# A change to a kernel

A Trainium2 kernel in Tile for eight cores. Each change is traced through the code before it is run; then its result is given, and at the end why.

## The inputs

From the reference program:

~~~python
kernel_name = 'mk_conv_seq_d1_conv_nchw512_5f3a53'
_drawn_inputs = setup_float32
def setup_float32(seed: int = 0):
    np.random.seed(seed)
    _w = jnp.asarray
    def _rec_inputs():
        import jax
        import jax.numpy as jnp
        _gk = jax.random.key(0)
        x = 7.22e-05 + 1 * jax.random.normal(jax.random.fold_in(_gk, 1), (16, 512, 32, 32), jnp.float32)
        return x
    x = _rec_inputs()
    def _L0_conv_setup():
        import jax, jax.numpy as jnp
        import numpy as np
        import math
        GROUPS = 32
        EPS = 1e-05
        NUM_HEADS = 8
        def group_norm(x, gamma, beta):
            B, C, T = x.shape
            xg = x.reshape(B, GROUPS, C // GROUPS, T)
            mean = xg.mean(axis=(2, 3), keepdims=True)
            var = xg.var(axis=(2, 3), keepdims=True)
            xn = (xg - mean) * jax.lax.rsqrt(var + EPS)
            return xn.reshape(B, C, T) * gamma[None, :, None] + beta[None, :, None]
        def qkv_attention(qkv, num_heads):
            B, C3, T = qkv.shape
            split = C3 // (3 * num_heads)
            q, k, v = jnp.split(qkv, 3, axis=1)
            scale = 1.0 / math.sqrt(math.sqrt(split))
            q = (q * scale).reshape(B * num_heads, split, T)
            k = (k * scale).reshape(B * num_heads, split, T)
            v = v.reshape(B * num_heads, split, T)
            w = jnp.einsum('bct,bcs->bts', q, k)
            w = jax.nn.softmax(w.astype(jnp.float32), axis=-1).astype(w.dtype)
            out = jnp.einsum('bts,bcs->bct', w, v)
            return out.reshape(B, -1, T)
        key = jax.random.key(0)
        ks = jax.random.split(key, 6)
        B, C, H, W = (16, 512, 32, 32)
        x = jax.random.normal(ks[0], (B, C, H, W), dtype=jnp.float32)
        gamma = jnp.ones((C,), jnp.float32)
        beta = jnp.zeros((C,), jnp.float32)
        w_qkv = jax.random.normal(ks[1], (3 * C, C), jnp.float32) * (1.0 / math.sqrt(C))
        b_qkv = jax.random.normal(ks[2], (3 * C,), jnp.float32) * 0.01
        w_proj = jax.random.normal(ks[3], (C, C), jnp.float32) * (1.0 / math.sqrt(C))
        b_proj = jax.random.normal(ks[4], (C,), jnp.float32) * 0.01
        return {'x': x, 'gamma': gamma, 'beta': beta, 'w_qkv': w_qkv, 'b_qkv': b_qkv, 'w_proj': w_proj, 'b_proj': b_proj}
    _L0_conv_all = _L0_conv_setup()
    _L0_conv_in = {k: v for k, v in _L0_conv_all.items() if k in ('gamma', 'beta', 'w_qkv', 'b_qkv', 'w_proj', 'b_proj', )}
    del _L0_conv_all
    return {
        "x": x,
        "L0_conv_gamma": _L0_conv_in["gamma"],
        "L0_conv_beta": _L0_conv_in["beta"],
        "L0_conv_w_qkv": _L0_conv_in["w_qkv"],
        "L0_conv_b_qkv": _L0_conv_in["b_qkv"],
        "L0_conv_w_proj": _L0_conv_in["w_proj"],
        "L0_conv_b_proj": _L0_conv_in["b_proj"],
    }
def setup_float32(seed=0):
    import zlib
    import numpy as np
    out = dict(_drawn_inputs(seed))
    spreads = {'L0_conv_gamma': (1.0, 0.2), 'L0_conv_beta': (0.0, 0.1)}
    factors = {'L0_conv_b_qkv': 5.983, 'L0_conv_b_proj': 6.11}
    for name, (base, spread) in spreads.items():
        noise = np.random.default_rng([zlib.crc32(name.encode()), seed]).standard_normal(out[name].shape)
        drawn = base * np.exp(spread * noise) if base else spread * noise
        out[name] = jnp.asarray(drawn.astype(out[name].dtype))
    for name, factor in factors.items():
        out[name] = (out[name] * factor).astype(out[name].dtype)
    return out
def setup_inputs():
    return {k: jnp.asarray(v).astype(jnp.bfloat16) for k, v in setup_float32(0).items()}
~~~

## The kernel

This version passes the check below.

~~~python
import concourse.bass as bass
from concourse import mybir
from concourse.libnrt import (
    PhysicalAddress,
    get_dma_mask_from_physical,
    logical_to_physical_core_id,
)
F32 = mybir.dt.float32
BF = mybir.dt.bfloat16
AF = mybir.ActivationFunctionType
ALU = mybir.AluOpType
ENG = mybir.EngineType
NCORES = 8
EPS = 1e-5
SAFE = 512.0
def input_shard_spec():
    return {}
def _rank0_route(arm):
    me = arm.logical % NCORES
    p0 = logical_to_physical_core_id(arm.logical - me, arm.node_id_4)
    return me, p0, PhysicalAddress.from_phys(p0).pnc
def _arrivals(arm, p0):
    total = 0
    for r in range(1, NCORES):
        src = logical_to_physical_core_id(arm.logical + r, arm.node_id_4)
        total += bin(get_dma_mask_from_physical(src, p0)).count("1")
    return total
def kernel(tc, ins, outs):
    nc = tc.nc
    x = ins["x"]
    gamma, beta = ins["L0_conv_gamma"], ins["L0_conv_beta"]
    w_qkv, b_qkv = ins["L0_conv_w_qkv"], ins["L0_conv_b_qkv"]
    w_proj, b_proj = ins["L0_conv_w_proj"], ins["L0_conv_b_proj"]
    out = outs[0]
    xv = x[:, :, :, :].rearrange("b (ct p) h w -> b ct p (h w)", p=128)
    outv = out[:, :, :, :].rearrange("(r b) c h w -> b r c (h w)", b=2)
    recv = [nc.dram_tensor(f"recv_{i}", [8, 128, no, 512], BF) for i, no in enumerate((4, 4, 2, 2))]
    with (
        tc.sbuf_pool(name="cst", bufs=1) as cst,
        tc.sbuf_pool(name="work", bufs=2) as work,
        tc.psum_pool(name="ps", bufs=2) as ps,
    ):
        recv += [cst.tile([128, 8, 1026], BF, name="recv4")]
        recv += [cst.tile([128, 8, 256], BF, name=f"recv{i}") for i in range(5, 9)]
        coll = tc.collective(
            replica_groups=[list(range(NCORES))],
            shared_outs=[r[:] for r in recv],
            sems=9,
        )
        body(tc, nc, x, out, coll, cst, work, ps, xv, outv, gamma, beta, w_qkv, b_qkv,
             w_proj, b_proj, recv)
def body(tc, nc, x, out, coll, cst, work, ps, xv, outv, gamma, beta, w_qkv, b_qkv,
         w_proj, b_proj, recv):
    ident = cst.tile([128, 128], BF, name="ident")
    nc.gpsimd.memset(ident[:], 0.0)
    nc.gpsimd.affine_select(
        out=ident[:], in_=ident[:], compare_op=ALU.not_equal, fill=1.0, base=0,
        pattern=[[-1, 128]], channel_multiplier=1)
    gmat = cst.tile([128, 8, 16], F32, name="gmat")
    nc.gpsimd.memset(gmat[:], 1.0 / 16.0)
    nc.gpsimd.affine_select(
        out=gmat[:], in_=gmat[:], compare_op=ALU.is_ge, fill=0.0, base=0,
        pattern=[[-16, 8], [0, 16]], channel_multiplier=1)
    nc.gpsimd.affine_select(
        out=gmat[:], in_=gmat[:], compare_op=ALU.is_ge, fill=0.0, base=15,
        pattern=[[16, 8], [0, 16]], channel_multiplier=-1)
    xn = [cst.tile([128, 4, 1024], BF, name=f"xn{b}") for b in range(2)]
    prow = cst.tile([24, 128], BF, name="prow")
    par = cst.tile([128, 24], F32, name="par")
    parb = cst.tile([128, 24], BF, name="parb")
    wT = cst.tile([128, 4, 1536], BF, name="wT")
    wpT = cst.tile([128, 4, 512], BF, name="wpT")
    nhalf = cst.tile([128, 4], F32, name="nhalf")
    nc.gpsimd.memset(nhalf[:], -0.5)
    pids = {e: e.partition_id() for e in (nc.sync, nc.scalar)}
    def load_x(b, ct, eng):
        eng.dma_start(out=xn[b][:, ct, :],
                      in_=xv[bass.ds(pids[eng] * 2 + b, 1), ct, :, :].rearrange("o p f -> (o p) f"))
    load_x(0, 0, nc.sync)
    load_x(0, 1, nc.scalar)
    load_x(0, 2, nc.sync)
    load_x(0, 3, nc.scalar)
    for o in (512, 0, 1024):
        nc.sync.dma_start_transpose(out=wT[:, :, o:o + 512], in_=w_qkv[o:o + 512, :])
    nc.gpsimd.dma_start(out=prow[0:4, :], in_=gamma[:].rearrange("(k p) -> k p", p=128))
    nc.gpsimd.dma_start(out=prow[4:8, :], in_=beta[:].rearrange("(k p) -> k p", p=128))
    nc.gpsimd.dma_start(out=prow[8:20, :], in_=b_qkv[:].rearrange("(k p) -> k p", p=128))
    nc.gpsimd.dma_start(out=prow[20:24, :], in_=b_proj[:].rearrange("(k p) -> k p", p=128))
    for ct in range(4):
        load_x(1, ct, nc.sync)
    nc.sync.dma_start_transpose(out=wpT[:], in_=w_proj[:, :])
    vT = [cst.tile([128, 8, 8, 65], BF, name=f"vT{b}") for b in range(2)]
    for b in range(2):
        nc.gpsimd.memset(vT[b][:, :, :, 64:65], 1.0)
    def mm_tile(shape=(128, 512), dt=F32):
        return ps.tile(list(shape), dt, name="f", bufs=2)
    scr = cst.tile([128, 1024], BF, name="scr")
    gst = [dict(
        st=cst.tile([128, 4, 2, 6], F32, name=f"bnst{b}"),
        mv=cst.tile([128, 4, 2], F32, name=f"mv{b}"),
        sq=cst.tile([128, 4], F32, name=f"sq{b}"),
        sa=cst.tile([128, 4], F32, name=f"sa{b}"),
        sb=cst.tile([128, 4], F32, name=f"sb{b}"),
    ) for b in range(2)]
    def gn_aggr(b, ct):
        t = gst[b]
        nc.vector.bn_aggr(t["mv"][:, ct, :], t["st"][:, ct, :, :].rearrange("p a b -> p (a b)"))
    def gn_stats(b, ct, halves=(0, 1), agg=True):
        for h in halves:
            nc.vector.bn_stats(gst[b]["st"][:, ct, h, :], xn[b][:, ct, h * 512:(h + 1) * 512])
        if agg and 1 in halves:
            gn_aggr(b, ct)
    def gn_sq(b, *sls):
        t = gst[b]
        for sl in sls:
            nc.vector.tensor_tensor(t["sq"][:, sl], t["mv"][:, sl, 0], t["mv"][:, sl, 0], ALU.mult)
        for sl in sls:
            nc.vector.tensor_tensor(t["mv"][:, sl, 1], t["mv"][:, sl, 1], t["sq"][:, sl], ALU.add)
    def gn_stats_act(b, ct, m):
        nc.scalar.activation(scr[:], xn[b][:, ct, :], (AF.Identity, AF.Square)[m],
                             scale=(1.0 / 1024, 1.0 / 32)[m], accum_out=gst[b]["mv"][:, ct, m:m + 1])
    def gn_coef(b):
        t = gst[b]
        mv, sq, sa, sb = t["mv"], t["sq"], t["sa"], t["sb"]
        gp = ps.tile([128, 4, 2], F32, name="f", bufs=2)
        nc.tensor.matmul(gp[:].rearrange("p a b -> p (a b)"), gmat[:].rearrange("p a b -> p (a b)"),
                         mv[:].rearrange("p a b -> p (a b)"), start=True, stop=True)
        nc.scalar.activation(sq[:], gp[:, :, 0], AF.Square)
        nc.vector.scalar_tensor_tensor(sa[:], gp[:, :, 1], EPS, sq[:], ALU.add, ALU.subtract)
        nc.vector.tensor_copy(sb[:], gp[:, :, 0])
        nc.gpsimd.tensor_tensor(sa[:], sa[:], nhalf[:], ALU.pow)
    def gn_coef2(b):
        t = gst[b]
        sa, sb = t["sa"], t["sb"]
        nc.vector.tensor_tensor(sb[:], sb[:], par[:, 0:4], ALU.mult)
        nc.vector.tensor_tensor(sb[:], sb[:], sa[:], ALU.mult)
        nc.vector.tensor_tensor(sa[:], sa[:], par[:, 0:4], ALU.mult)
        nc.vector.tensor_tensor(sb[:], par[:, 4:8], sb[:], ALU.subtract)
    def gn_apply(eng, b, ct, sl):
        t = gst[b]
        v = xn[b][:, ct, sl]
        if eng is nc.scalar:
            eng.activation(v, v, AF.Identity, scale=t["sa"][:, ct:ct + 1], bias=t["sb"][:, ct:ct + 1])
        else:
            eng.tensor_scalar(v, v, t["sa"][:, ct:ct + 1], t["sb"][:, ct:ct + 1], ALU.mult, ALU.add)
    q_t = {(b, p): None for b in range(2) for p in range(4)}
    k_t = dict(q_t)
    def qk_chunk(b, p, which, half):
        d = (q_t, k_t)[which]
        if d[b, p] is None:
            d[b, p] = work.tile([128, 1024], BF, name=f"{'qk'[which]}{p}", bufs=1)
        ot = which * 4 + p
        pt = mm_tile()
        for i, ct in enumerate((0, 1, 3, 2)):
            nc.tensor.matmul(pt[:], wT[:, ct, ot * 128:(ot + 1) * 128],
                             xn[b][:, ct, half * 512:(half + 1) * 512],
                             start=i == 0, stop=i == 3)
        nc.vector.tensor_scalar(d[b, p][:, half * 512:(half + 1) * 512], pt[:],
                                par[:, 8 + ot:9 + ot], None, ALU.add)
    I16 = mybir.dt.int16
    kab, mqs = {}, {}
    def mq_item(b, p, half):
        if half == 0:
            mqs[b, p] = work.tile([128, 3], F32, name="mq", bufs=3)
        nc.vector.tensor_reduce(mqs[b, p][:, half:half + 1], q_t[b, p][:, half * 512:(half + 1) * 512],
                                mybir.AxisListType.X, ALU.max, apply_absolute_value=True)
    def ka_item(b, p):
        kab[b, p] = work.tile([128, 1024], BF, name="kab", bufs=2)
        nc.vector.tensor_scalar(kab[b, p][:].bitcast(I16), k_t[b, p][:].bitcast(I16), 0x7FFF, None,
                                ALU.bitwise_and)
    def ck_item(b, p):
        m, i = mqs[b, p], 4 * b + p
        nc.vector.tensor_tensor(m[:, 2:3], m[:, 0:1], m[:, 1:2], ALU.max)
        mm = work.tile([128, 2], BF, name="mqm", bufs=3)
        nc.vector.tensor_scalar(mm[:], hmask[:], m[:, 2:3], None, ALU.mult)
        bp = ps.tile([128, 8, 2], F32, name="f", bufs=2)
        for s in range(8):
            nc.tensor.matmul(bp[:, s, :], kab[b, p][:, s * 128:(s + 1) * 128], mm[:], start=True, stop=True)
        nc.vector.tensor_reduce(m[:, 0:1], bp[:].rearrange("p a b -> p (a b)"), mybir.AxisListType.X, ALU.max)
        nc.vector.tensor_scalar(sc[:, i:i + 1], m[:, 0:1], SAFE, 0.125, ALU.is_le, ALU.mult)
    def flag_item():
        fl = work.tile([128, 1], F32, name="fl", bufs=1)
        nc.vector.tensor_reduce(fl[:], sc[:], mybir.AxisListType.X, ALU.min)
        nc.vector.tensor_scalar(stage_t[3][:, 1024:1025], fl[:], 0.1, None, ALU.is_ge)
    def v_chunk(b, tt):
        pt = mm_tile()
        for ct in range(4):
            nc.tensor.matmul(pt[:], xn[b][:, ct, tt * 128:(tt + 1) * 128],
                             wT[:, ct, 1024:1536], start=ct == 0, stop=ct == 3)
        nc.vector.tensor_copy(vT[b][:, tt, :, 0:64], pt[:].rearrange("p (h d) -> p h d", h=8))
    blocks = [(0, 0, 512), (0, 512, 512), (1, 0, 512), (1, 512, 256), (1, 768, 256)]
    units = [(k, p) for k in range(5) for p in range(4)]
    steps, first, last = [], [], []
    for u, (k, p) in enumerate(units):
        first.append(len(steps))
        steps += [(u, i) for i in range(8 if blocks[k][2] == 512 else 4)]
        last.append(len(steps) - 1)
    pT, hsb, hT = {}, {}, {}
    stage_t = [cst.tile([128, 4 * w + 2 * (k == 3)], BF, name=f"stage{k}") for k, (_, _, w) in enumerate(blocks)]
    stage = [t[:, 0:4 * w].rearrange("p (o t) -> p o t", o=4) for t, (_, _, w) in zip(stage_t, blocks)]
    nc.gpsimd.memset(stage_t[3][:, 1024:1026], 1.0)
    nc.gpsimd.memset(recv[4][:, :, 1024:1026], 1.0)
    ones = cst.tile([128, 1], F32, name="ones")
    nc.gpsimd.memset(ones[:], 1.0)
    sc = cst.tile([128, 8], F32, name="sc")
    hmask = cst.tile([128, 2], F32, name="hmask")
    nc.gpsimd.memset(hmask[:], 0.0)
    nc.gpsimd.memset(hmask[0:64, 0:1], 1.0)
    nc.gpsimd.memset(hmask[64:128, 1:2], 1.0)
    bpc = cst.tile([128, 4], F32, name="bpc")
    def ptv(u):
        w = blocks[units[u][0]][2]
        return pT[u][:].rearrange("p (s h t) -> p s h t", s=8, h=2)if w == 512 else \
            pT[u][:, 0:4096].rearrange("p (s h t) -> p s h t", s=8, h=2)
    def qk_step(u, i, sp=None):
        k, p = units[u]
        b, t0, w = blocks[k]
        n = 512 // w
        if i == 0:
            pT[u] = work.tile([128, 8192], BF, name="pT", bufs=3)
        if sp is None:
            sp = ps.tile([128, 2, 512], F32, name="s", bufs=3)
        for j in range(n):
            s = i * n + j
            for h in range(2):
                nc.tensor.matmul(sp[:, h, j * w:(j + 1) * w],
                                 k_t[b, p][64 * h:64 * h + 64, s * 128:(s + 1) * 128],
                                 q_t[b, p][64 * h:64 * h + 64, t0:t0 + w],
                                 start=True, stop=True)
        return lambda: nc.scalar.activation(
            ptv(u)[:, i * n:(i + 1) * n, :, :],
            sp[:].rearrange("p h (j t) -> p j h t", j=n), AF.Exp,
            scale=sc[:, 4 * b + p:4 * b + p + 1])
    def av_mm(pt, u, a, h, tt, s, start, stop):
        k, p = units[u]
        nc.tensor.matmul(pt[:, a, h, :], ptv(u)[:, s, h, tt * 128:(tt + 1) * 128],
                         vT[blocks[k][0]][:, s, 2 * p + h, :], start=start, stop=stop)
    def av_norm(pt, u, t2):
        rc = work.tile([128, 2, 2], F32, name="rc", bufs=4)
        nc.vector.reciprocal(rc[:], pt[:, :, :, 64])
        nc.vector.tensor_tensor(hsb[u][:, 2 * t2:2 * t2 + 2, :, :], pt[:, :, :, 0:64],
                                rc[:].unsqueeze(3).to_broadcast([128, 2, 2, 64]), ALU.mult)
    def av_tile(u, t2):
        if t2 == 0:
            hsb[u] = work.tile([128, 4, 2, 64], BF, name="hsb", bufs=3)
        return ps.tile([128, 2, 2, 65], F32, name="f", bufs=2)
    def av_item(u, t2):
        pt = av_tile(u, t2)
        for a in range(2):
            for h in range(2):
                for s in range(8):
                    av_mm(pt, u, a, h, 2 * t2 + a, s, s == 0, s == 7)
        av_norm(pt, u, t2)
    def tr_item(u):
        k, p = units[u]
        n = blocks[k][2] // 128
        pt = mm_tile((128, n, 128), BF)
        for tt in range(n):
            nc.tensor.transpose(pt[:, tt, :], hsb[u][:, tt, :, :].rearrange("p a b -> p (a b)"), ident[:])
        if k not in hT:
            hT[k] = work.tile([128, 4, 512], BF, name="hT", bufs=2)
        nc.vector.tensor_copy(hT[k][:, p, 0:n * 128], pt[:].rearrange("p a b -> p (a b)"))
    def proj_mm(pt, k, ot, p, **kw):
        nc.tensor.matmul(pt, wpT[:, p, ot * 128:(ot + 1) * 128], hT[k][:, p, 0:blocks[k][2]], **kw)
    def proj_chunk(k, ot):
        b, t0, w = blocks[k]
        pt = mm_tile((128, w))
        for p in range(4):
            proj_mm(pt[:], k, ot, p, start=p == 0, stop=p == 3)
        nc.vector.scalar_tensor_tensor(stage[k][:, ot, :], pt[:], bpc[:, ot:ot + 1],
                                       xn[b][:, ot, t0:t0 + w], ALU.add, ALU.add)
    def bias_item():
        pt = mm_tile((128, 4))
        for ot in range(4):
            for p in range(4):
                nc.tensor.matmul(pt[:, ot:ot + 1], wpT[:, p, ot * 128:(ot + 1) * 128],
                                 parb[:, 16 + p:17 + p], start=p == 0, stop=p == 3)
        nc.vector.tensor_tensor(bpc[:], pt[:], par[:, 20:24], ALU.add)
    pieces = [(0, 0, 4), (1, 0, 4), (2, 0, 2), (2, 2, 2), (3, 0, 4)] + [(4, ot, 1) for ot in range(4)]
    def send(piece):
        k, o0, no = pieces[piece]
        b, t0, w = blocks[k]
        own = stage[k][:, o0:o0 + no, :]
        src = stage_t[3][:] if k == 3 else stage[k][:, o0, :] if k == 4 else own
        ov = outv[b]
        buf = recv[piece]
        sem = cc.sems[piece]
        for arm in tc.SwitchCoreId([ENG.Pool, ENG.SP]):
            me, p0, pnc = _rank0_route(arm)
            if me:
                cc.remote_dma(buf[me] if k < 3 else buf[:, me, :], src, remote_sem=sem, pid=pnc,
                              routing_id=arm.pa.rid,
                              dma_engine_mask=get_dma_mask_from_physical(arm.pa.phys, p0))
            else:
                if piece == 0:
                    cc.wait_entry_barrier(synchronizes=[r[:] for r in recv])
                nc.sync.dma_start(
                    out=ov[0, o0 * 128:(o0 + no) * 128, t0:t0 + w].rearrange("(o p) t -> p o t", p=128),
                    in_=own)
                cc.wait_inc(sem, _arrivals(arm, p0), acquire=[buf[:]])
                for i in range(no):
                    o = ov[1:8, (o0 + i) * 128:(o0 + i + 1) * 128, t0:t0 + w]
                    if k < 3:
                        nc.sync.dma_start(out=o, in_=buf[1:8, :, i, :])
                    else:
                        nc.sync.dma_start(out=o.rearrange("r p t -> p r t"), in_=buf[:, 1:8, i * w:(i + 1) * w])
    def exact():
        ov = out[:, :, :, :].rearrange("b (ot p) h w -> b p ot (h w)", p=128)
        with tc.For_i(0, 2 * NCORES, 1) as bb:
            for ct in range(4):
                nc.sync.dma_start(out=xn[0][:, ct, :],
                                  in_=xv[bass.ds(bb, 1), ct, :, :].rearrange("o p f -> (o p) f"))
            for ct in range(4):
                gn_stats(0, ct)
            gn_sq(0, slice(0, 4))
            gn_coef(0)
            gn_coef2(0)
            for ct in range(4):
                gn_apply(nc.vector, 0, ct, slice(0, 1024))
            for d in (q_t, k_t):
                for p in range(4):
                    d[0, p] = None
            for p in range(4):
                for which in range(2):
                    for half in range(2):
                        qk_chunk(0, p, which, half)
            for tt in range(8):
                v_chunk(0, tt)
            for tb in range(2):
                ht = work.tile([128, 4, 512], BF, name="hT", bufs=2)
                for p in range(4):
                    hs = work.tile([128, 4, 2, 64], BF, name="hsb", bufs=3)
                    for tt in range(4):
                        for h in range(2):
                            rows = slice(64 * h, 64 * h + 64)
                            t0 = tb * 512 + tt * 128
                            sp = ps.tile([128, 1024], F32, name="s", bufs=3)
                            for j in range(2):
                                nc.tensor.matmul(sp[:, j * 512:(j + 1) * 512], q_t[0, p][rows, t0:t0 + 128],
                                                 k_t[0, p][rows, j * 512:(j + 1) * 512], start=True, stop=True)
                            mx = work.tile([128, 2], F32, name="mx", bufs=2)
                            nc.vector.tensor_reduce(mx[:, 0:1], sp[:], mybir.AxisListType.X, ALU.max)
                            nc.vector.tensor_scalar(mx[:, 1:2], mx[:, 0:1], -0.125, None, ALU.mult)
                            pe = work.tile([128, 8, 128], BF, name="pe", bufs=2)
                            nc.scalar.activation(pe[:].rearrange("p s f -> p (s f)"), sp[:], AF.Exp,
                                                 scale=0.125, bias=mx[:, 1:2])
                            tq = ps.tile([128, 8, 128], BF, name="f", bufs=2)
                            for s in range(8):
                                nc.tensor.transpose(tq[:, s, :], pe[:, s, :], ident[:])
                            pt = work.tile([128, 8, 128], BF, name="pt", bufs=2)
                            nc.vector.tensor_copy(pt[:], tq[:])
                            o = ps.tile([128, 65], F32, name="f", bufs=2)
                            for s in range(8):
                                nc.tensor.matmul(o[:], pt[:, s, :], vT[0][:, s, 2 * p + h, :],
                                                 start=s == 0, stop=s == 7)
                            rc = work.tile([128, 1], F32, name="rx", bufs=2)
                            nc.vector.reciprocal(rc[:], o[:, 64:65])
                            nc.vector.tensor_scalar(hs[:, tt, h, :], o[:, 0:64], rc[:], None, ALU.mult)
                    tq = mm_tile((128, 4, 128), BF)
                    for tt in range(4):
                        nc.tensor.transpose(tq[:, tt, :], hs[:, tt, :, :].rearrange("p a b -> p (a b)"), ident[:])
                    nc.vector.tensor_copy(ht[:, p, :], tq[:].rearrange("p a b -> p (a b)"))
                for ot in range(4):
                    pt = mm_tile()
                    for p in range(4):
                        nc.tensor.matmul(pt[:], wpT[:, p, ot * 128:(ot + 1) * 128], ht[:, p, :],
                                         start=p == 0, stop=p == 3)
                    nc.vector.scalar_tensor_tensor(stage[tb][:, ot, :], pt[:], bpc[:, ot:ot + 1],
                                                   xn[0][:, ot, tb * 512:(tb + 1) * 512], ALU.add, ALU.add)
                nc.sync.dma_start(
                    out=ov[bass.ds(bb, 1), :, :, tb * 512:(tb + 1) * 512].rearrange("o p c t -> (o p) c t"),
                    in_=stage[tb][:])
    items, byname = [], {}
    def item(name, cost, dve, fn, *args, ready=0, dl=126, preds=(), exp=None):
        it = dict(name=name, cost=cost, dve=dve, run=lambda: fn(*args), ready=ready, dl=dl,
                  preds=[byname[q] for q in preds if q in byname], exp=exp, done=None)
        items.append(it)
        byname[name] = it
    MM = 1052
    def guard_items(b, p):
        for h in range(2):
            item(("mq", b, p, h), 0, 560, mq_item, b, p, h, preds=[("qk", b, p, 0, h)])
        item(("ka", b, p), 0, 310, ka_item, b, p, preds=[("qk", b, p, 1, 0), ("qk", b, p, 1, 1)])
        item(("ck", b, p), 8 * 33, 250, ck_item, b, p, dl=first[8 * b + p] - 1,
             preds=[("mq", b, p, 0), ("mq", b, p, 1), ("ka", b, p)])
    for tt in range(8):
        item(("v", 0, tt), MM, 600, v_chunk, 0, tt)
    for p in range(4):
        for w, h in ((1, 0), (0, 0), (1, 1), (0, 1)):
            if p == 0:
                continue
            need = first[p] + (4 if w == 1 and h == 1 else 0) if (w, h) != (0, 1) else first[4 + p]
            item(("qk", 0, p, w, h), MM, 660, qk_chunk, 0, p, w, h, dl=first[p] - 4)
        if p:
            guard_items(0, p)
    for ct in (2, 3):
        for h in range(2):
            item(("st", ct, h), 0, 650, gn_stats, 1, ct, (h,), ready=8 + 8 * (ct - 2) + 4 * h)
    item("sq", 0, 80, gn_sq, 1, slice(2, 4), preds=[("st", ct, h) for ct in (2, 3) for h in range(2)])
    for ct in range(2):
        for m in range(2):
            item(("sta", ct, m), 0, 0, gn_stats_act, 1, ct, m, ready=6 + 6 * ct + 3 * m)
    item("coef", 430, 500, gn_coef, 1, preds=["sq"] + [("sta", ct, m) for ct in range(2) for m in range(2)], dl=24)
    item("coef2", 0, 300, gn_coef2, 1, preds=["coef"])
    for ct in range(4):
        item(("ap", ct), 0, 0, gn_apply, nc.gpsimd, 1, ct, slice(0, 1024), preds=["coef2"])
    aps = [("ap", ct) for ct in range(4)]
    for tt in range(8):
        item(("v", 1, tt), MM, 600, v_chunk, 1, tt, preds=aps, ready=36)
    for p in range(4):
        for w, h in ((1, 0), (0, 0), (1, 1), (0, 1)):
            need = first[8 + p] + (4 if w == 1 and h == 1 else 0) if (w, h) != (0, 1) else first[12 + p]
            item(("qk", 1, p, w, h), MM, 660, qk_chunk, 1, p, w, h, dl=first[8 + p] - 4,
                 ready=last[4 + p] + 1, preds=aps)
        guard_items(1, p)
    item("flag", 0, 200, flag_item, preds=[("ck", b, p) for b in range(2) for p in range(4)], dl=110)
    item("bias", 300, 100, bias_item, ready=20, dl=40)
    nlast = len(units) - 1
    for u, (k, p) in enumerate(units[:-1]):
        n = blocks[k][2] // 256
        b = blocks[k][0]
        lim = first[u + 3] if u + 3 <= nlast else 124 if u + 3 == nlast + 1 else 999
        if p == 3:
            pd = {0: 56, 1: 80, 3: last[15] + 6}.get(k, last[u] + 12)
            lim = min(lim, last[u] + (6 if k > 1 else 8))
        for t2 in range(n):
            item(("av", u, t2), 1060, 450, av_item, u, t2, exp=last[u], dl=lim,
                 preds=[("v", b, tt) for tt in range(8)])
        item(("tr", u), 66 * 2 * n, 165 * n, tr_item, u, preds=[("av", u, t2) for t2 in range(n)],
             dl=lim + (1 if p == 3 else 2))
        if p == 3:
            for ot in range(4):
                item(("pj", k, ot), MM * n // 2, 330 * n, proj_chunk, k, ot,
                     preds=["bias"] + [("tr", u - q) for q in range(4)], dl=pd + ot)
            for i, (kk, o0, no) in enumerate(pieces):
                if kk == k:
                    item(("send", i), 0, 0, send, i, preds=[("pj", k, o0 + j) for j in range(no)] + ["flag"] * (k == 3),
                         dl=pd + o0 + no)
    for it in reversed(items):
        for q in it["preds"]:
            q["dl"] = min(q["dl"], it["dl"] - 1)
    junk = cst.tile([128, 512], BF, name="junk")
    def warm(n):
        jp = ps.tile([128, 512], F32, name="s", bufs=3)
        for _ in range(n):
            nc.tensor.matmul(jp[:], junk[:, 0:128], junk[:], start=True, stop=True)
    ck = dict(pe=0.0, act=0.0, dve=0.0, f=0)
    fbank, sbank, expd = [0.0, 0.0], [0.0, 0.0, 0.0], {}
    def emit(it):
        for q in it["preds"]:
            if q["done"] is None:
                emit(q)
        it["run"]()
        items.remove(it)
        if it["name"][0] == "sta":
            ck["act"] = max(ck["act"], ck["pe"]) + 1050
        if it["cost"] == 0:
            ck["dve"] = max(ck["dve"], ck["pe"]) + it["dve"] if it["dve"] else ck["dve"]
        else:
            i = ck["f"]
            ck["f"] ^= 1
            ck["pe"] = max(ck["pe"], fbank[i], max([q["done"] for q in it["preds"]], default=0)) + it["cost"]
            ck["dve"] = max(ck["dve"], ck["pe"] + 200) + it["dve"]
            fbank[i] = ck["dve"] + 60
        it["done"] = max(ck["dve"] + 60, ck["pe"] + {"ap": 9000, "coef": 1800, "sta": 3000}.get(
            it["name"] if isinstance(it["name"], str) else it["name"][0], 0))
    def emit_steps(g, n):
        ex = []
        ck["pe"] += 109
        for j in range(n):
            ck["pe"] = max(ck["pe"], sbank[(g + j) % 3]) + 263
            ck["act"] = max(ck["act"], ck["pe"] + 200) + 910
            sbank[(g + j) % 3] = ck["act"] + 60
            expd[g + j] = ck["act"] + 60
            ex.append(qk_step(*steps[g + j]))
        ck["pe"] += 109
        for e in ex:
            e()
    def BURST(g):
        return 3 if g < 112 else 2
    def ok(it, g):
        return it["ready"] <= g and all(q["done"] is not None and q["done"] <= ck["pe"] for q in it["preds"]) \
            and (it["exp"] is None or expd.get(it["exp"], 1e18) <= ck["pe"])
    def rate(g):
        best, c = 0.0, 0.0
        for it in sorted(items, key=lambda it: it["dl"]):
            if it["dl"] < 200:
                c += it["cost"]
                best = max(best, c / max(1, it["dl"] - g))
        return best
    cc = None
    with tc.manual_schedule(engines={ENG.PE, ENG.Activation, ENG.DVE}):
        nc.vector.memset(junk[:], 0.0)
        nc.vector.memset(gst[0]["sq"][:], 0.0)
        nc.scalar.activation(scr[:, 0:1], junk[:, 0:1], AF.Exp)
        warm(23)
        gn_stats_act(0, 2, 0)
        gn_stats_act(0, 2, 1)
        for ct in (0, 1, 3):
            gn_stats(0, ct, agg=False)
        for ct in (0, 1, 3):
            gn_aggr(0, ct)
        gn_sq(0, slice(0, 2), slice(3, 4))
        gn_coef(0)
        pp = ps.tile([128, 24], BF, name="s", bufs=3)
        nc.tensor.transpose(pp[:], prow[:], ident[0:24, 0:24])
        nc.vector.tensor_copy(par[:], pp[:])
        gn_coef2(0)
        warm(10)
        for h, ct, e in ((0, 0, nc.vector), (0, 3, nc.scalar), (0, 1, nc.vector), (0, 2, nc.vector),
                         (1, 3, nc.scalar), (1, 0, nc.vector), (1, 2, nc.scalar), (1, 1, nc.vector)):
            gn_apply(e, 0, ct, slice(h * 512, h * 512 + 512))
        nc.vector.tensor_copy(parb[:], par[:])
        qk_chunk(0, 0, 1, 0)
        qk_chunk(0, 0, 0, 0)
        mq_item(0, 0, 0)
        qk_chunk(0, 0, 1, 1)
        ka_item(0, 0)
        qk_chunk(0, 0, 0, 1)
        mq_item(0, 0, 1)
        for tt in range(2):
            byname["v", 0, tt]["done"] = 0.0
            items.remove(byname["v", 0, tt])
            v_chunk(0, tt)
        byname["ck", 0, 0] = dict(done=0.0)
        ck_item(0, 0)
        emit_steps(0, 2)
        with coll as cc:
            g, carry, end = 2, 0.0, first[nlast]
            while g < end:
                n = min(BURST(g), end - g)
                quota = carry + n * rate(g)
                emit_steps(g, n)
                g += n
                for it in sorted(items, key=lambda it: it["dl"]):
                    if it["done"] is None and it["dl"] < g:
                        quota -= it["cost"]
                        emit(it)
                while True:
                    c = [it for it in items if ok(it, g)]
                    if not c:
                        break
                    it = min(c, key=lambda it: (it["cost"] > 0, it["dl"]))
                    wait = max([sbank[(g + j) % 3] - ck["pe"] - 372 * j for j in range(BURST(g))])
                    fw = fbank[ck["f"]] - ck["pe"] if it["cost"] else 0
                    if it["cost"] and (it["cost"] / 2 > quota and wait < 150 or
                                       fw > 200 and wait < fw and it["dl"] > g + 1):
                        break
                    quota -= it["cost"]
                    emit(it)
                carry = min(max(quota, -1000), 1000)
            k, u = 4, nlast
            b, t0, w = blocks[k]
            acc = [None, None]
            def acc_mm(e, p):
                if p == 0:
                    acc[e] = ps.tile([128, 2, 256], F32, name="s", bufs=3)
                for j in range(2):
                    if p == 0:
                        nc.tensor.matmul(acc[e][:, j, :], ident[:], xn[b][:, 2 * e + j, t0:t0 + w],
                                         start=j == 0, stop=False)
                    proj_mm(acc[e][:, j, :], k, 2 * e + j, p, start=False, stop=p == 3 and j == 1)
            def av_last(pt, ss):
                for s in ss:
                    for a in range(2):
                        for h in range(2):
                            av_mm(pt, u, a, h, a, s, s + a + h == 0, s + a + h == 9)
            for i in range(2):
                qk_step(u, i)()
            rest = sorted([it for it in items if it["name"] != ("av", u - 1, 0) and it["name"] != ("tr", u - 1)],
                          key=lambda it: it["dl"])
            for it in rest:
                if it["done"] is None:
                    emit(it)
            qk_step(u, 2)()
            qk_step(u, 3)()
            emit(byname["av", u - 1, 0])
            for p in range(2):
                acc_mm(0, p)
            pt = av_tile(u, 0)
            av_last(pt, range(4))
            for p in range(2):
                acc_mm(1, p)
            emit(byname["tr", u - 1])
            av_last(pt, range(4, 8))
            for e in range(2):
                acc_mm(e, 2)
            av_norm(pt, u, 0)
            tr_item(u)
            for e in range(2):
                acc_mm(e, 3)
            for j in range(2):
                nc.vector.tensor_scalar(stage[k][:, j, :], acc[0][:, j, :], bpc[:, j:j + 1], None, ALU.add)
                nc.scalar.activation(stage[k][:, j + 2, :], acc[1][:, j, :], AF.Identity,
                                     bias=bpc[:, j + 2:j + 3])
            for ot in (0, 2, 1, 3):
                send(5 + ot)
            cnt = cst.tile([128, 1], F32, name="cnt")
            tot = cst.tile([1, 1], mybir.dt.int32, name="tot")
            nc.vector.tensor_reduce(cnt[:], recv[4][:, :, 1024], mybir.AxisListType.X, ALU.add)
            nc.vector.tensor_tensor(cnt[:], cnt[:], stage_t[3][:, 1024:1025], ALU.add)
            tp = ps.tile([1, 1], F32, name="f", bufs=2)
            nc.tensor.matmul(tp[:], cnt[:], ones[:], start=True, stop=True)
            nc.vector.tensor_copy(tot[:], tp[:])
    safe = nc.values_load(tot[0:1, 0:1], min_val=0, max_val=9 * 128,
                          skip_runtime_bounds_check_because="a sum of 9 * 128 zeros and ones")
    with tc.If(safe < 9 * 128):
        exact()
~~~

## The check

Each version is built for the chip and then run in the instruction-level simulator with its race detector on. The run must end, and the outputs must be finite and agree with the reference within bounds. A version can fail by a data race, a semaphore race, a deadlock, NaN or inf, wrong values, a read of memory that it has not written, or a refusal by the build. The simulator fills memory that was never written with NaN and refuses most reads of bytes that still belong to an earlier tile. Tile gives a tile its slot at its first write; tiles of one tag take their slots in the order in which the code first writes them, while other ready work may be reordered; a deadlock over slots is found when the kernel is built. The race detector takes semaphore waits and drains, with what follows from them, as order. Queue order serves between TensorE's matmuls and transposes, except in the row-tile case below; on another engine it does not order a compute instruction's write after an earlier compute instruction's read, whatever the distance. It also counts as data races, when nothing orders them, two engines on one PSUM bank and 32-partition quadrant, reads included; two matmuls from different row tiles of one tiling mode into one bank and quadrant; and two Pool instructions in which different Q7 cores both read or both write the same 16 partitions, the cores being counted from each operand's start partition. A wait on an engine's compute instruction covers its earlier compute instructions. Most reads of SBUF or PSUM bytes last written under another tensor's name are refused, padding included.

## Change 1, to the kernel above

~~~diff
--- before.py
+++ after.py
@@ -12,7 +12,7 @@
 ENG = mybir.EngineType
 NCORES = 8
 EPS = 1e-5
-SAFE = 512.0
+SAFE = 64.0
 def input_shard_spec():
     return {}
 def _rank0_route(arm):
@@ -68,6 +68,7 @@
     prow = cst.tile([24, 128], BF, name="prow")
     par = cst.tile([128, 24], F32, name="par")
     parb = cst.tile([128, 24], BF, name="parb")
+    parq = cst.tile([128, 4], F32, name="parq")
     wT = cst.tile([128, 4, 1536], BF, name="wT")
     wpT = cst.tile([128, 4, 512], BF, name="wpT")
     nhalf = cst.tile([128, 4], F32, name="nhalf")
@@ -145,43 +146,54 @@
             eng.tensor_scalar(v, v, t["sa"][:, ct:ct + 1], t["sb"][:, ct:ct + 1], ALU.mult, ALU.add)
     q_t = {(b, p): None for b in range(2) for p in range(4)}
     k_t = dict(q_t)
-    def qk_chunk(b, p, which, half):
+    I16 = mybir.dt.int16
+    kmx, qab = {}, {}
+    def qk_chunk(b, p, which, half, act=False):
         d = (q_t, k_t)[which]
         if d[b, p] is None:
             d[b, p] = work.tile([128, 1024], BF, name=f"{'qk'[which]}{p}", bufs=1)
         ot = which * 4 + p
+        sl = slice(half * 512, (half + 1) * 512)
         pt = mm_tile()
         for i, ct in enumerate((0, 1, 3, 2)):
-            nc.tensor.matmul(pt[:], wT[:, ct, ot * 128:(ot + 1) * 128],
-                             xn[b][:, ct, half * 512:(half + 1) * 512],
+            nc.tensor.matmul(pt[:], wT[:, ct, ot * 128:(ot + 1) * 128], xn[b][:, ct, sl],
                              start=i == 0, stop=i == 3)
-        nc.vector.tensor_scalar(d[b, p][:, half * 512:(half + 1) * 512], pt[:],
-                                par[:, 8 + ot:9 + ot], None, ALU.add)
-    I16 = mybir.dt.int16
-    kab, mqs = {}, {}
-    def mq_item(b, p, half):
+        if act:
+            nc.scalar.activation(d[b, p][:, sl], pt[:], AF.Identity, scale=1.0 if which else 0.125,
+                                 bias=par[:, 8 + ot:9 + ot] if which else parq[:, p:p + 1])
+        else:
+            nc.vector.tensor_scalar(d[b, p][:, sl], pt[:], par[:, 8 + ot:9 + ot],
+                                    None if which else 0.125, ALU.add, *(() if which else (ALU.mult,)))
+    def kmax(b, p, half):
         if half == 0:
-            mqs[b, p] = work.tile([128, 3], F32, name="mq", bufs=3)
-        nc.vector.tensor_reduce(mqs[b, p][:, half:half + 1], q_t[b, p][:, half * 512:(half + 1) * 512],
+            kmx[b, p] = (work.tile([128, 2], F32, name="km", bufs=3), work.tile([128, 2], BF, name="km0", bufs=3),
+                         work.tile([128, 2], BF, name="km1", bufs=3))
+        m, m0, m1 = kmx[b, p]
+        nc.vector.tensor_reduce(m[:, half:half + 1], k_t[b, p][:, half * 512:(half + 1) * 512],
                                 mybir.AxisListType.X, ALU.max, apply_absolute_value=True)
-    def ka_item(b, p):
-        kab[b, p] = work.tile([128, 1024], BF, name="kab", bufs=2)
-        nc.vector.tensor_scalar(kab[b, p][:].bitcast(I16), k_t[b, p][:].bitcast(I16), 0x7FFF, None,
+        if half == 0:
+            nc.vector.tensor_scalar(m0[:], hmask[:], m[:, 0:1], None, ALU.mult)
+        else:
+            nc.vector.scalar_tensor_tensor(m1[:], hmask[:], m[:, 1:2], m0[:], ALU.mult, ALU.max)
+    def qabs(b, p, half):
+        qab[b, p, half] = work.tile([128, 512], BF, name="qab", bufs=4)
+        nc.vector.tensor_scalar(qab[b, p, half][:].bitcast(I16),
+                                q_t[b, p][:, half * 512:(half + 1) * 512].bitcast(I16), 0x7FFF, None,
                                 ALU.bitwise_and)
-    def ck_item(b, p):
-        m, i = mqs[b, p], 4 * b + p
-        nc.vector.tensor_tensor(m[:, 2:3], m[:, 0:1], m[:, 1:2], ALU.max)
-        mm = work.tile([128, 2], BF, name="mqm", bufs=3)
-        nc.vector.tensor_scalar(mm[:], hmask[:], m[:, 2:3], None, ALU.mult)
-        bp = ps.tile([128, 8, 2], F32, name="f", bufs=2)
-        for s in range(8):
-            nc.tensor.matmul(bp[:, s, :], kab[b, p][:, s * 128:(s + 1) * 128], mm[:], start=True, stop=True)
-        nc.vector.tensor_reduce(m[:, 0:1], bp[:].rearrange("p a b -> p (a b)"), mybir.AxisListType.X, ALU.max)
-        nc.vector.tensor_scalar(sc[:, i:i + 1], m[:, 0:1], SAFE, 0.125, ALU.is_le, ALU.mult)
+    def ck_item(b, p, half):
+        i = 8 * b + 2 * p + half
+        bp = ps.tile([128, 4, 2], F32, name="f", bufs=2)
+        for s in range(4):
+            nc.tensor.matmul(bp[:, s, :], qab[b, p, half][:, s * 128:(s + 1) * 128], kmx[b, p][2][:],
+                             start=True, stop=True)
+        mx = work.tile([128, 1], F32, name="mxb", bufs=3)
+        nc.vector.tensor_reduce(mx[:], bp[:].rearrange("p a b -> p (a b)"), mybir.AxisListType.X, ALU.max)
+        nc.vector.tensor_scalar(sc[:, i:i + 1], mx[:], SAFE, None, ALU.is_le)
+    def chunk(b, p, which, half):
+        qk_chunk(b, p, which, half)
+        (kmax if which else qabs)(b, p, half)
     def flag_item():
-        fl = work.tile([128, 1], F32, name="fl", bufs=1)
-        nc.vector.tensor_reduce(fl[:], sc[:], mybir.AxisListType.X, ALU.min)
-        nc.vector.tensor_scalar(stage_t[3][:, 1024:1025], fl[:], 0.1, None, ALU.is_ge)
+        nc.vector.tensor_reduce(stage_t[3][:, 1024:1025], sc[:], mybir.AxisListType.X, ALU.min)
     def v_chunk(b, tt):
         pt = mm_tile()
         for ct in range(4):
@@ -202,7 +214,7 @@
     nc.gpsimd.memset(recv[4][:, :, 1024:1026], 1.0)
     ones = cst.tile([128, 1], F32, name="ones")
     nc.gpsimd.memset(ones[:], 1.0)
-    sc = cst.tile([128, 8], F32, name="sc")
+    sc = cst.tile([128, 16], F32, name="sc")
     hmask = cst.tile([128, 2], F32, name="hmask")
     nc.gpsimd.memset(hmask[:], 0.0)
     nc.gpsimd.memset(hmask[0:64, 0:1], 1.0)
@@ -230,7 +242,7 @@
         return lambda: nc.scalar.activation(
             ptv(u)[:, i * n:(i + 1) * n, :, :],
             sp[:].rearrange("p h (j t) -> p j h t", j=n), AF.Exp,
-            scale=sc[:, 4 * b + p:4 * b + p + 1])
+            scale=sc[:, 8 * b + 2 * p + t0 // 512:][:, 0:1])
     def av_mm(pt, u, a, h, tt, s, start, stop):
         k, p = units[u]
         nc.tensor.matmul(pt[:, a, h, :], ptv(u)[:, s, h, tt * 128:(tt + 1) * 128],
@@ -340,10 +352,10 @@
                                                  k_t[0, p][rows, j * 512:(j + 1) * 512], start=True, stop=True)
                             mx = work.tile([128, 2], F32, name="mx", bufs=2)
                             nc.vector.tensor_reduce(mx[:, 0:1], sp[:], mybir.AxisListType.X, ALU.max)
-                            nc.vector.tensor_scalar(mx[:, 1:2], mx[:, 0:1], -0.125, None, ALU.mult)
+                            nc.vector.tensor_scalar(mx[:, 1:2], mx[:, 0:1], -1.0, None, ALU.mult)
                             pe = work.tile([128, 8, 128], BF, name="pe", bufs=2)
                             nc.scalar.activation(pe[:].rearrange("p s f -> p (s f)"), sp[:], AF.Exp,
-                                                 scale=0.125, bias=mx[:, 1:2])
+                                                 bias=mx[:, 1:2])
                             tq = ps.tile([128, 8, 128], BF, name="f", bufs=2)
                             for s in range(8):
                                 nc.tensor.transpose(tq[:, s, :], pe[:, s, :], ident[:])
@@ -371,28 +383,24 @@
                     out=ov[bass.ds(bb, 1), :, :, tb * 512:(tb + 1) * 512].rearrange("o p c t -> (o p) c t"),
                     in_=stage[tb][:])
     items, byname = [], {}
-    def item(name, cost, dve, fn, *args, ready=0, dl=126, preds=(), exp=None):
+    def item(name, cost, dve, fn, *args, ready=0, dl=126, preds=(), exp=None, post=0):
         it = dict(name=name, cost=cost, dve=dve, run=lambda: fn(*args), ready=ready, dl=dl,
-                  preds=[byname[q] for q in preds if q in byname], exp=exp, done=None)
+                  preds=[byname[q] for q in preds if q in byname], exp=exp, post=post, done=None)
         items.append(it)
         byname[name] = it
     MM = 1052
-    def guard_items(b, p):
-        for h in range(2):
-            item(("mq", b, p, h), 0, 560, mq_item, b, p, h, preds=[("qk", b, p, 0, h)])
-        item(("ka", b, p), 0, 310, ka_item, b, p, preds=[("qk", b, p, 1, 0), ("qk", b, p, 1, 1)])
-        item(("ck", b, p), 8 * 33, 250, ck_item, b, p, dl=first[8 * b + p] - 1,
-             preds=[("mq", b, p, 0), ("mq", b, p, 1), ("ka", b, p)])
+    def qk_items(b, p, ready=0, preds=()):
+        for w, h in ((1, 0), (1, 1), (0, 0), (0, 1)):
+            u = 8 * b + p + 4 * (w == 0 and h == 1)
+            item(("qk", b, p, w, h), MM, 660, chunk, b, p, w, h, dl=first[u] - 4, ready=ready, preds=preds,
+                 post=(170, 710)[w])
+            if w == 0:
+                item(("ck", b, p, h), 120, 150, ck_item, b, p, h, dl=first[u] - 1,
+                     preds=[("qk", b, p, 0, h), ("qk", b, p, 1, 0), ("qk", b, p, 1, 1)])
     for tt in range(8):
         item(("v", 0, tt), MM, 600, v_chunk, 0, tt)
     for p in range(4):
-        for w, h in ((1, 0), (0, 0), (1, 1), (0, 1)):
-            if p == 0:
-                continue
-            need = first[p] + (4 if w == 1 and h == 1 else 0) if (w, h) != (0, 1) else first[4 + p]
-            item(("qk", 0, p, w, h), MM, 660, qk_chunk, 0, p, w, h, dl=first[p] - 4)
-        if p:
-            guard_items(0, p)
+        qk_items(0, p)
     for ct in (2, 3):
         for h in range(2):
             item(("st", ct, h), 0, 650, gn_stats, 1, ct, (h,), ready=8 + 8 * (ct - 2) + 4 * h)
@@ -408,12 +416,8 @@
     for tt in range(8):
         item(("v", 1, tt), MM, 600, v_chunk, 1, tt, preds=aps, ready=36)
     for p in range(4):
-        for w, h in ((1, 0), (0, 0), (1, 1), (0, 1)):
-            need = first[8 + p] + (4 if w == 1 and h == 1 else 0) if (w, h) != (0, 1) else first[12 + p]
-            item(("qk", 1, p, w, h), MM, 660, qk_chunk, 1, p, w, h, dl=first[8 + p] - 4,
-                 ready=last[4 + p] + 1, preds=aps)
-        guard_items(1, p)
-    item("flag", 0, 200, flag_item, preds=[("ck", b, p) for b in range(2) for p in range(4)], dl=110)
+        qk_items(1, p, last[4 + p] + 1, aps)
+    item("flag", 0, 200, flag_item, preds=[("ck", b, p, h) for b in range(2) for p in range(4) for h in range(2)], dl=112)
     item("bias", 300, 100, bias_item, ready=20, dl=40)
     nlast = len(units) - 1
     for u, (k, p) in enumerate(units[:-1]):
@@ -462,6 +466,7 @@
             ck["pe"] = max(ck["pe"], fbank[i], max([q["done"] for q in it["preds"]], default=0)) + it["cost"]
             ck["dve"] = max(ck["dve"], ck["pe"] + 200) + it["dve"]
             fbank[i] = ck["dve"] + 60
+        ck["dve"] += it["post"]
         it["done"] = max(ck["dve"] + 60, ck["pe"] + {"ap": 9000, "coef": 1800, "sta": 3000}.get(
             it["name"] if isinstance(it["name"], str) else it["name"][0], 0))
     def emit_steps(g, n):
@@ -469,7 +474,9 @@
         ck["pe"] += 109
         for j in range(n):
             ck["pe"] = max(ck["pe"], sbank[(g + j) % 3]) + 263
-            ck["act"] = max(ck["act"], ck["pe"] + 200) + 910
+            k, p = units[steps[g + j][0]]
+            ck["act"] = max(ck["act"], ck["pe"] + 200,
+                            byname["ck", blocks[k][0], p, blocks[k][1] // 512]["done"] or 0) + 910
             sbank[(g + j) % 3] = ck["act"] + 60
             expd[g + j] = ck["act"] + 60
             ex.append(qk_step(*steps[g + j]))
@@ -511,19 +518,19 @@
                          (1, 3, nc.scalar), (1, 0, nc.vector), (1, 2, nc.scalar), (1, 1, nc.vector)):
             gn_apply(e, 0, ct, slice(h * 512, h * 512 + 512))
         nc.vector.tensor_copy(parb[:], par[:])
-        qk_chunk(0, 0, 1, 0)
-        qk_chunk(0, 0, 0, 0)
-        mq_item(0, 0, 0)
+        nc.gpsimd.tensor_scalar(parq[:], par[:, 8:12], 0.125, None, ALU.mult)
+        qk_chunk(0, 0, 1, 0, act=True)
+        kmax(0, 0, 0)
         qk_chunk(0, 0, 1, 1)
-        ka_item(0, 0)
-        qk_chunk(0, 0, 0, 1)
-        mq_item(0, 0, 1)
-        for tt in range(2):
-            byname["v", 0, tt]["done"] = 0.0
-            items.remove(byname["v", 0, tt])
-            v_chunk(0, tt)
-        byname["ck", 0, 0] = dict(done=0.0)
-        ck_item(0, 0)
+        qk_chunk(0, 0, 0, 0, act=True)
+        kmax(0, 0, 1)
+        qabs(0, 0, 0)
+        v_chunk(0, 0)
+        ck_item(0, 0, 0)
+        ck["dve"] = 1000.0
+        for n in (("qk", 0, 0, 1, 0), ("qk", 0, 0, 1, 1), ("qk", 0, 0, 0, 0), ("ck", 0, 0, 0), ("v", 0, 0)):
+            items.remove(byname[n])
+            byname[n]["done"] = 1000.0
         emit_steps(0, 2)
         with coll as cc:
             g, carry, end = 2, 0.0, first[nlast]
~~~

### Trace

1. The diff in order.
   - `SAFE` goes from 512 to 64.
   - New constant tile `parq` [128,4] F32.
   - `qk_chunk` gains an ACT evacuation path, and q is scaled by 0.125.
   - `mq_item`/`ka_item` are replaced by `kmax` (tags `km`, `km0`, `km1`, bufs=3) and `qabs` (tag `qab`, bufs=4).
   - `ck_item` runs per half, with a [128,4,2] PSUM tile in tag `f` and SBUF tag `mxb`.
   - `flag_item` reduces `sc` straight into `stage_t[3]`; `sc` grows to 16 columns.
   - The Exp scale index becomes `8*b + 2*p + t0//512`.
   - `exact()` loses its 0.125 factors.
   - `qk_items` replaces `guard_items`, with new deadlines and a `post` cost.
   - `emit_steps` reads `byname["ck", ...]`; the prologue is reordered.

2. Scaling. With w=0 the DVE path computes (pt + bias)·0.125. The ACT path computes 0.125·pt + `parq`, where `parq` is 0.125·`par[:, 8:12]`, the q bias. The two agree. For k, scale is 1.0 with bias `par[:, 12]`, also consistent. The bound 64 on scaled scores equals 512 unscaled. The Exp scale is now the 0/1 flag itself, and `exact()` uses scale 1 with -max. The values close.

3. New operands. `nc.gpsimd.tensor_scalar(parq[:], par[:, 8:12], ...)` reads SBUF only, so the Trainium skill's rule that GpSimd cannot touch PSUM is kept. `par` is written by the DVE copy before it, and Tile adds the cross-engine wait. `qab` viewed as int16 has 512 elements on both sides. `m0` is written at half 0, before half 1 reads it. `hmask` is memset before use. Legal.

4. The `sc` columns. ck indices 8b+2p+half run from 0 to 15, each written by one item. The Exp for block (1,768) reads 8+2p+1, which is the half-1 column. `flag_item` lists all 16 ck items as preds, so no column is unwritten there. For unit 4, `ck(0,0,1)` has dl 31; g runs 2,5,...,29,32, and at g=32 the forced loop emits dl<32, before step 32 is issued. `sc` is written in time in code order.

5. Does a rotating tag run out of slots? The lifetimes are these.
   - `km` is last read in `kmax` half 1.
   - `km0` is also last read there.
   - `km1` is read by `kmx[b, p][2][:]` in both `ck_item(b,p,0)` and `ck_item(b,p,1)`, so it lives until the half-1 check.
   - `qab` lives from `qabs` to the ck of its own half.

   The short-lived tags rotate without trouble; `km1` needs its order worked out.

6. Deadlines from `qk_items`, with first[u]=8u for units of the first three blocks: `u = 8 * b + p + 4 * (w == 0 and h == 1)`. For b=0:
   - k chunks and q half 0: p=1 gives dl 4, p=2 gives 12, p=3 gives 20.
   - q half 1: p=0 has u=4 and dl 28, p=1 has dl 36, p=2 has 44, p=3 has 52.
   - `ck(0,0,1)` has dl first[4]-1 = 31.

   The reverse loop can only lower a pred's deadline. `ck(0,0,1)` asks its q chunk for at most 30, and it already stands at 28. `flag` at dl 112 asks the ck items for at most 111. So neither `qk(0,0,0,1)` nor `ck(0,0,1)` is pulled forward.

7. Emission order. All the qk(0,…) items have ready=0 and no preds, so `ok` holds for each. The greedy pick is `min(c, key=lambda it: (it["cost"] > 0, it["dl"]))`, and the forced loop is sorted by dl as well. Therefore `qk(0,3,1,0)` and `qk(0,3,1,1)` at dl 20 are emitted before `qk(0,0,0,1)` at dl 28, whatever the modelled clock says. The prologue emits only `ck_item(0, 0, 0)`; half 1 of p=0 is not in it.

8. `km1` by hand with three slots. First writes, in code order:
   - `kmax(0,0,1)` in the prologue takes slot 0.
   - `kmax(0,1,1)` at dl 4 takes slot 1.
   - `kmax(0,2,1)` at dl 12 takes slot 2.
   - `kmax(0,3,1)` at dl 20 needs a fourth slot.

   Which tile can be free by then? Tile (0,0) waits for `ck(0,0,1)`; (0,1) for `ck(0,1,1)`, whose q half comes at dl 36; (0,2) for `ck(0,2,1)`, at dl 44. All three are emitted after `kmax(0,3,1)`. No slot can be released ahead of that write.

9. Could the engines run past it? PE, ACT and DVE are under `tc.manual_schedule`, so their code order is kept. On DVE, the `scalar_tensor_tensor(m1[:], ...)` of (0,3) waits for the matmuls of `ck_item(0,0,1)`. Those matmuls read `qab[0,0,1]`, written by `qabs(0,0,1)` on DVE, which is later in DVE's order than the waiting write. That closes a cycle. PE closes another: `ck_item(0,3,0)` at dl 23 reads `km1` of (0,3) and stands before `ck_item(0,0,1)` on PE. A tile's release depends on all its accessors, so reuse does not simply overwrite (0,0).

10. Does the old kernel's bufs=3 excuse this? There `mq` and `mqm` served one ck per (b,p), due at first[8b+p]-1, before the next p's check; lifetimes ended in p order. Here the half-1 check was moved four units later while the maximum kept three slots, so four values of p overlap. The suspicion stands.

11. Remaining places. `qab` needs few slots: q half 0 of p is consumed by dl first[p]-1, and the half-1 tiles begin at dl 28. The `f` PSUM tag takes one tile per ck and releases it after the DVE reduce, in order. The items removed in the prologue all exist in `items`, because `qk_items(0, 0)` adds them. The min reduce into bf16 carries only 0 and 1.

12. Weighing. The slot cycle on `km1` follows from the fixed code order, on every schedule, and is found while building, ahead of any run-time value or race. The forecast is a deadlock over the fourth `km1` tile, `kmax(0,3,1)` against `ck(0,0,1)`.

Verdict before the run: it deadlocks (chance of passing: 4 in 100).

### Result

The version deadlocked.

~~~text
concourse.bass_interp.DeadlockException: Deadlock detected!
Tile km1_412 (needed by I-444, InstTensorScalarPtr from kernel.py::177) is waiting for a slot of tag 'km1' (without tag= or offset=, a tile's tag is its name) of pool 'work' (bufs=3); all of that tag's slots are held by km1_265, km1_332, km1_361.
Tile f_475 (needed by I-476, InstMatmult from kernel.py::200) is waiting for a slot of tag 'f' (without tag= or offset=, a tile's tag is its name) of pool 'ps' (bufs=2); all of that tag's slots are held by f_446, f_469.
If the tiles on a line above must be live at the same time, raise bufs= for their tag or give some of them another tag.
Core 0, ins I-451, InstTensorScalarPtr from kernel.py::165 deadlocked waiting for instruction I-444, InstTensorScalarPtr from kernel.py::177 to start in instruction I-451
Core 0, ins I-453, InstTensorScalarPtr from kernel.py::180 deadlocked waiting for instruction I-451, InstTensorScalarPtr from kernel.py::165 to complete in instruction I-453
Core 0, ins I-466, InstBNStats from kernel.py::111 deadlocked waiting for instruction I-453, InstTensorScalarPtr from kernel.py::180 to start in instruction I-466
Core 0, ins I-467, InstBNStatsAggregate from kernel.py::108 deadlocked waiting for instruction I-466, InstBNStats from kernel.py::111 to complete in instruction I-467
Core 0, ins I-474, InstTensorCopy from kernel.py::202 deadlocked waiting for instruction I-467, InstBNStatsAggregate from kernel.py::108 to start in instruction I-474
Core 0, ins I-477, InstMatmult from kernel.py::200 deadlocked waiting for instruction I-476, InstMatmult from kernel.py::200 to start in instruction I-477
Core 0, ins I-478, InstMatmult from kernel.py::200 deadlocked waiting for instruction I-477, InstMatmult from kernel.py::200 to start in instruction I-478
Core 0, ins I-480, InstTensorCopy from kernel.py::202 deadlocked waiting for instruction I-479, InstMatmult from kernel.py::200 to complete in instruction I-480
[cut]
~~~

## Trying a fix

Steps 8 and 9 found this: km1_412 is the fourth tile, and km1_265, km1_332 and km1_361 hold the three slots. Four values of p need bufs=4. The ck deadline first[u] - 1 also lets a three-step burst starting at 14 read step 16's scale unwritten; first[u] - 3 forces it earlier.

~~~diff
--- before.py
+++ after.py
@@ -168,5 +168,5 @@
         if half == 0:
             kmx[b, p] = (work.tile([128, 2], F32, name="km", bufs=3), work.tile([128, 2], BF, name="km0", bufs=3),
-                         work.tile([128, 2], BF, name="km1", bufs=3))
+                         work.tile([128, 2], BF, name="km1", bufs=4))
         m, m0, m1 = kmx[b, p]
         nc.vector.tensor_reduce(m[:, half:half + 1], k_t[b, p][:, half * 512:(half + 1) * 512],
@@ -396,5 +396,5 @@
                  post=(170, 710)[w])
             if w == 0:
-                item(("ck", b, p, h), 120, 150, ck_item, b, p, h, dl=first[u] - 1,
+                item(("ck", b, p, h), 120, 150, ck_item, b, p, h, dl=first[u] - 3,
                      preds=[("qk", b, p, 0, h), ("qk", b, p, 1, 0), ("qk", b, p, 1, 1)])
     for tt in range(8):
~~~

Four slots carry the first batch. The second batch's k chunks become ready at 40, 48, 56 and 64, after the matching half-1 checks are forced out, so each finds a free slot. The extra slot is tiny in SBUF, and check deadlines still follow their q chunks at first[u] - 4. The remaining risk is a fault elsewhere in the changed emission order, such as a slot or scale column that the deadlock hid. A pass is the likelier outcome. Chance of passing: 85 in 100.

The patched version passed the check.

The run confirms the deadlock is gone; the patched version was not run on a chip. For the check the patch cures the fault: a fourth `km1` slot, for a little more SBUF, keeps the split check. The deadline hunk was not run alone, so its need is not proven: a check with deadline 15 could still be picked before the burst at 14, so that burst need not read an unwritten scale. It may issue checks earlier.

## Why change 1 failed

The rule that decides the case, that a tile's first write waits for a free slot of its tag, is in the section on the check and in the message, and a slot is free only after all accessors of its tile. Before the change there was one check per (b,p), due in p order at first[8b+p]-1, so the `mq` and `mqm` tiles of each (b,p) were finished early and three slots were enough.

On a chip. The build stops while the instructions are being ordered, so no program exists and nothing reaches a chip.

The trace in hindsight. The forecast of a deadlock was right. Step 8 decided it, by listing four first writes against three `km1` slots; steps 6 and 7 supplied the deadlines and the order, and step 9 closed the cycle on DVE. Step 11 errs on one detail: `qk_items(0, 0)` does not add the item `("v", 0, 0)`, which the loop over `v_chunk` before it adds; all the removed items do exist. The result settles the doubt of step 10, that three slots for the maximum were too few. Step 11's claim that `qab` needs few slots is borne out as far as the patched version goes: it passed with `bufs=4` for `qab` and `bufs=3` for `km` and `km0`. Step 4 works out the forced emission of a check for unit 4 alone. For unit 2 the deadline 15 does not force the check before the burst at 14, so there the order rested on the greedy pick; no run shows that it would have failed.

To carry over. When a check is split so that one part runs much later, list which rotating tiles the later part still reads, and go through the first writes of that tag in emission order: at each one, the earlier tiles that still have a use after it, where that use depends on this write or on work behind it by data or an engine's fixed order, must together with the new tile fit in `bufs`.
